# A change to a kernel

A Trainium2 kernel in raw Bass. Each change is traced through the code before it is run; then its result is given, and at the end why.

## The inputs

The reference program's inputs, by name, type and shape:

~~~text
x: float32 [8, 112, 256]
ctx_1024: float32 [8, 375, 256]
mask_BxS2_ik0: int32 [8, 375]
mask_BxS2_bk0: bool [8, 375]
mask_SxS2_bk1: bool [112, 375]
g_xattn: float32 [2]
g_ffn: float32 [2]
L0_xattn_w_q: float32 [256, 256]
L0_xattn_w_kv: float32 [256, 512]
L0_xattn_w_proj: float32 [256, 256]
L0_xattn_b_proj: float32 [256]
L0_xattn_g_x: float32 [256]
L0_xattn_b_x: float32 [256]
L0_xattn_g_kv: float32 [256]
L0_xattn_b_kv: float32 [256]
L0_ffn_clip_x: float32 [1]
L0_ffn_clip_down: float32 [1]
L0_ffn_w_gate: float32 [704, 256]
L0_ffn_w_up: float32 [704, 256]
L0_ffn_w_down: float32 [256, 704]
L1_xattn_Wq: float32 [256, 256]
L1_xattn_Wk: float32 [256, 256]
L1_xattn_Wv: float32 [256, 256]
L1_xattn_Wo: float32 [256, 256]
L1_xattn_bo: float32 [256]
L1_ffn_w_gate: float32 [704, 256]
L1_ffn_w_up: float32 [704, 256]
L1_ffn_w_down: float32 [256, 704]
~~~

## The kernel

This version passes the check below. Parts that the changes do not touch are left out, as marked.

~~~python
from contextlib import ExitStack
import concourse.bass as bass
from concourse import mybir
F32 = mybir.dt.float32
BF16 = mybir.dt.bfloat16
I32 = mybir.dt.int32
U32 = mybir.dt.uint32
U8 = mybir.dt.uint8
ALU = mybir.AluOpType
ACT = mybir.ActivationFunctionType
AX = mybir.AxisListType
NB, SQ, D = 8, 112, 256
SK, KC, KP = 375, 3, 125
H, HD = 16, 16
NF, FP, FC = 704, 768, 6
HALF = D // 128
GROUP = 4
NS = 3
STEPS = KC * (H // GROUP)
BLK = 16
WCOLS = FC * D
NBUF = 3
MW = -(-SK // 4)
EPS = 1e-5
QMAX = 127.0
SPLIT_TERMS = [(0, 0), (1, 0), (2, 0), (0, 1), (1, 1), (0, 2)]
ROWS_QK = HD * len(SPLIT_TERMS)
ROWS_S = ROWS_QK + 3
ROWS_T = ROWS_S + 3
# ... lines 30 to 32 left out
ROUND_INT = 1.5 * 2.0 ** 23
ROUND_FP4 = 2.0 ** 22
WHALF = FC * D // 2
# ... lines 36 to 38 left out
STAGE = {"T": "behind", "PV": "behind", "OUT": "behind", "S": "here", "A": "here", "K1": "ahead", "kh": "ahead",
# ... lines 40 to 42 left out
class Batch:
    def __init__(self, i, c):
        self.i, self.c = i, c
        self.n = i * NBUF + c
        self.buf = c % NBUF
        self.turn = i + c // NBUF
        self.reused = not isinstance(i, int) or c >= NBUF
    def shift(self, k):
        return Batch(self.i, self.c + k)
class Fp4Tiles:
    def __init__(self, step, steps, take, parts, n):
        self.step, self.steps, self.n = step, steps, n
        self.src, self.norm, self.const, self.grid = (take(parts, [n]) for _ in range(4))
# ... lines 56 to 59 left out
def steps(behind, here, ahead, far):
    exists = {"behind": behind, "here": here, "ahead": ahead, "far": far, "side": behind and far}
    for name in ORDER:
        kind = name.rstrip("0123456789")
        stage = STAGE.get(name, STAGE.get(kind, "side"))
        if exists[stage]:
            yield kind, int(name[len(kind):] or 0), stage
# ... lines 67 to 79 left out
def build_program(nc, a, out):
    ctx = ExitStack()
    with ctx:
        def sb(name, shape, dt=F32):
            return ctx.enter_context(nc.sbuf_tensor(name, shape, dt))
        def sem(name):
            return ctx.enter_context(nc.semaphore(name))
        psum = ctx.enter_context(nc.psum_tensor("psum", [128, 8, 512], F32))
        banks = [psum[:, i, :] for i in range(8)]
        s_bank, t_bank, pv_bank, prep = banks[0:3], banks[3:5], banks[5], banks[6:8]
        k_scr = nc.dram_tensor("k_scr", [NBUF, 3, D, SK], BF16).ap()
        q_scr = nc.dram_tensor("q_scr", [NBUF, 3, D, SQ], BF16).ap()
        keep_scr = nc.dram_tensor("keep_scr", [2, NB + 2, SK], BF16).ap()
        one_scr = nc.dram_tensor("one_scr", [2, H, SK], BF16).ap()
        fill_scr = nc.dram_tensor("fill_scr", [NB + 2, 3, SK], BF16).ap()
        x = sb("x", [SQ, NB + 1, D])
        ident = sb("ident", [128, 128])
        identb = sb("identb", [128, GROUP, 128], BF16)
# ... lines 98 to 102 left out
        x_stat = sb("x_stat", [SQ, NB, 6])
# ... lines 104 to 107 left out
        w_k = [sb(f"w_k{l}", [128, HALF, D]) for l in range(2)]
        w_v = [sb(f"w_v{l}", [128, HALF, D]) for l in range(2)]
# ... lines 110 to 112 left out
        w8 = [sb(f"w8_{n}", [128, WCOLS], BF16) for n in range(3)]
        wT1 = [sb(f"wT1_{n}", [128, WCOLS]) for n in range(3)]
        w8_max = sb("w8_max", [128, FC])
        w8_inv = sb("w8_inv", [128, FC])
# ... lines 117 to 123 stand in the diff
        w4_inv = sb("w4_inv", [128, WHALF // BLK])
        w4_tiny = sb("w4_tiny", [1, 2])
        ARENA = 27400
        arena = sb("arena", [128, ARENA])
        at = [0]
        def take(parts, dims, dt=F32):
            n = 1
            for d in dims:
                n *= d
            size = {F32: 1, I32: 1, U32: 1, BF16: 2, U8: 4}[dt]
            words = -(-n // size)
            words += words % 2
            v = arena[0:parts, at[0]:at[0] + words]
            at[0] += words
            assert at[0] <= ARENA, at[0]
            v = (v if dt == F32 else v.bitcast(dt))[:, 0:n]
            if len(dims) > 1:
                names = "abcd"[:len(dims)]
                v = v.rearrange(f"p ({' '.join(names)}) -> p {' '.join(names)}",
                                **{k: d for k, d in zip(names[1:], dims[1:])})
            return v
        craw = [take(128, [KC * D]) for _ in range(NBUF)]
        keepb = [take(128, [SK], BF16) for _ in range(NBUF)]
        xn = take(SQ, [D])
        ctxT0 = take(128, [HALF, SK])
        xT = take(128, [HALF, SQ])
        k32 = take(128, [HALF, SK])
        kr = take(128, [HALF, SK])
        kparts = take(128, [3, HALF, SK], BF16)
        q32 = take(128, [HALF, SQ])
# ... lines 154 to 162 stand in the diff
        oT = take(128, [GROUP, SQ])
        nmax = take(SQ, [H])
# ... lines 165 to 168 left out
        at[0] = PROLOGUE
# ... lines 170 to 176 left out
        m_int = take(NB + 2, [SK], I32)
        m_bytes = take(NB + 2, [MW], I32)
# ... lines 179 to 197 stand in the diff
        f_zq = take(SQ, [D])
        f_zT = take(128, [HALF, SQ])
# ... lines 200 to 203 left out
        x_loaded, ctx_loaded, small_loaded = sem("x_loaded"), [sem(f"ctx_loaded{i}") for i in range(2)], sem("small_loaded")
        w_o0_loaded = sem("w_o0_loaded")
        masks_loaded, w1_loaded = sem("masks_loaded"), sem("w1_loaded")
        ffn_w_loaded = [sem(f"ffn_w_loaded{l}") for l in range(2)]
        ident_ready, mask_rows_ready, mask_rows_stored = sem("ident_ready"), sem("mask_rows_ready"), sem("mask_rows_stored")
# ... lines 209 to 215 stand in the diff
        prologue_done, const_rows = sem("prologue_done"), [sem(f"const_rows{l}") for l in range(2)]
        const_step = sem("const_step")
        attn = []
        for l in range(2):
# ... lines 220 to 225 left out
                if l == 0 or n not in ("ctx_normed", "cT_mm", "cT0_ready", "cT1_ready")})
            for n in ("ctx_loaded", "rows_loaded"):
# ... lines 228 to 234 stand in the diff
        block = ctx.enter_context(nc.Block())
        @block.sync
        def _(sp):
# ... lines 238 to 248 left out
            sp.dma_start(one_scr[0], m_one).then_inc(one_stored, 16)
            sp.dma_start(one_scr[1], m_zero).then_inc(one_stored, 16)
            sp.wait_ge(mask_rows_ready, 1)
# ... lines 252 to 257 stand in the diff
                    if b.reused and l == 0:
# ... lines 259 to 278 stand in the diff
                                     q_scr[b.buf, part].rearrange("(h d) n -> d h n", d=HD)
                                     ).then_inc(s["rows_loaded"][b.buf], 16)
# ... lines 281 to 326 stand in the diff
            sp.wait_ge(y_stored, 16 * NB)
        @block.gpsimd
        def _(pool):
# ... lines 330 to 339 left out
            for l in range(2):
                s = attn[l]
                if l == 0:
                    pool.memset(w4_tiny[:, :], 0.0).then_inc(w4_ready, 1)
                    pool.wait_ge(prologue_done, 1)
                    pool.wait_ge(mask_rows_stored, 32)
# ... lines 346 to 355 stand in the diff
                    pool.wait_ge(s[resid], b.n + 1)
                    if b.reused or b.c:
                        pool.wait_ge(s[stored], b.n * 48)
                    pool.tensor_tensor(parts[:, 2], rest, parts[:, 1], ALU.subtract).then_inc(s[low], 1)
                def prepare(b):
                    split(b, q32, qparts, qr, "qh_ready", "qr_ready", "qm_ready", "ql_ready", "q_stored")
                    split(b, k32, kparts, kr, "kh_ready", "kr_ready", "km_ready", "kl_ready", "k_stored")
                def iteration(b, behind, here, ahead, far):
# ... lines 364 to 368 left out
                    if quantise_weights:
                        w = w4[b.c - 1][:, bass.ds(b.i * WHALF, WHALF)]
                        blocks, wide = w.rearrange("p (r n) -> p r n", n=BLK), [128, WHALF // BLK, BLK]
# ... lines 372 to 381 left out
                        pool.tensor_tensor(w, w4_const[:, :], w, ALU.subtract).then_inc(w4_pool, 1)
                        pool.wait_ge(w4_pool, b.n * 3)
# ... lines 384 to 391 stand in the diff
                    pool.wait_ge(g1["zT_mm"], m)
                pool.tensor_tensor(f_z.blocks(f_zq), f_z.blocks(f_z.grid), f_z.scale.unsqueeze(2).to_broadcast(f_z.wide), ALU.mult
# ... lines 394 to 410 left out
        def _(act):
# ... lines 412 to 418 left out
            for n, (dst, src) in enumerate(((lt[3][0:SQ, 0:NB], lt[2][0:SQ, 0:NB]), (lt[3][0:SQ, 0:NB], lt[2][0:SQ, 0:NB]),
                                            (lt[3][0:KP, :], lt[2][0:KP, :]))):
# ... lines 421 to 429 stand in the diff
                        act.activation(xT, bank[:, 0:HALF * SQ].rearrange("p (f n) -> p f n", f=HALF), ACT.Copy
                                       ).then_inc(s["xT_ready"], 1)
                    elif kind == "X" and l == 0:
                        act.wait_ge(s["cT_mm"], m.n * 2 + k + 1)
                        act.activation(ctxT0[:, k, :], bank[:, 0:SK], ACT.Copy).then_inc(s[f"cT{k}_ready"], 1)
                    elif kind == "Q":
                        act.wait_ge(s["q_mm"], m.n + 1)
                        if m.reused or m.c:
                            act.wait_ge(s["ql_ready"], m.n)
                        for f in range(HALF):
# ... lines 440 to 446 stand in the diff
                                       bank[0:KP, 0:D].rearrange("p (h d) -> p h d", h=H), ACT.Copy).then_inc(s["v_ready"], 1)
                    elif kind in ("kh", "qh"):
                        src, parts, name, halves = (k32, kparts, "k", HALF) if kind == "kh" else (q32, qparts, "q", HALF)
                        act.wait_ge(s[name + "32_ready"], (m.n + 1) * halves)
                        if m.reused or m.c:
                            act.wait_ge(s[name + "_stored"], m.n * 48)
                        act.activation(parts[:, 0], src, ACT.Copy).then_inc(s[name + "h_ready"], 1)
                    elif kind in ("km", "qm"):
                        src, parts, name = (kr, kparts, "k") if kind == "km" else (qr, qparts, "q")
                        act.wait_ge(s[name + "r_ready"], m.n + 1)
                        act.activation(parts[:, 1], src, ACT.Copy).then_inc(s[name + "m_ready"], 1)
# ... lines 458 to 464 stand in the diff
                            act.activation(nmT, s_bank[A_BANK][0:3 * H, :].bitcast(BF16)[:, 0:SQ], ACT.Copy).then_inc(s["nmT_ready"], 1)
                        elif kind == "T":
                            act.wait_ge(s["t_mm"], t.n * STEPS + k + 1)
                            act.activation(pr[k % 3], t_bank[k % 2][0:KP, 0:GROUP * SQ], ACT.Exp).then_inc(s["p_ready"], 1)
                        elif kind == "W" and k == 1 and l == 0:
                            act.wait_ge(w4_pool, b.n * 3 - 2)
                            act.wait_ge(ffn_w_loaded[1], 48)
# ... lines 472 to 490 stand in the diff
            act.activation(zT[:, 0, :], banks[0].bitcast(BF16)[:, 0:NB * SQ], ACT.Copy).then_inc(g0["zT0_ready"], 1)
            for n in range(2 * FC):
                act.wait_ge(g0["gate_mm"], n + 1)
                if n >= 2:
# ... lines 495 to 500 stand in the diff
            act.wait_ge(var_ready, 6)
# ... lines 502 to 526 left out
        def _(dve):
            count = [0]
            def chain(instruction):
                instruction.then_inc(step, 1)
                count[0] += 1
                dve.wait_ge(step, count[0])
# ... lines 533 to 595 left out
            def quantise_int8(n):
# ... lines 597 to 607 left out
                chain(last)
                chain(dve.tensor_scalar(w, w, -QMAX - 1.0, ROUND_INT, ALU.max, ALU.add))
# ... lines 610 to 616 stand in the diff
                            dve.wait_ge(s["kl_ready"], m.n)
                        dve.wait_ge(s["ctx_loaded"][m.buf], (m.turn + 1) * 32)
                        dve.scalar_tensor_tensor(k32[:, k, :], prep[BANK_OF[kind][k]][:, 0:SK], b_k[l][:, k:k + 1], keepb[m.buf],
                                                 ALU.add, ALU.mult).then_inc(s["k32_ready"], 1)
# ... lines 621 to 634 left out
                def iteration(b, behind, here, ahead, far):
                    t, m = b.shift(-1), b.shift(1)
                    for kind, k, stage in steps(behind, here, ahead, far):
# ... lines 638 to 696 left out
                        elif kind == "OUT":
                            dve.wait_ge(s["out_mm"], t.n + 1)
# ... lines 699 to 704 stand in the diff
                dve.memset(gm[0:1, 14:15], 0.0).then_inc(s["x_done"], 1)
# ... lines 706 to 726 stand in the diff
            def global_max(n, parts, scale_of, scale, inverse):
                dve.wait_ge(g0["colT_mm"], n + 1)
                dve.tensor_reduce(gm[0:1, 1:2], prep[1][0:1, 0:parts], AX.X, ALU.max).then_inc(g0["max_ready"], 1)
                dve.wait_ge(g0["bc_mm"], n + 1)
# ... lines 731 to 737 stand in the diff
            dve.tensor_reduce(gm[0:SQ, 0:1], z, AX.XY, ALU.max, apply_absolute_value=True).then_inc(g0["col_ready"], 1)
            global_max(0, SQ, gates[:, 4:5], gm[:, 2:3], gm[:, 3:4])
# ... lines 740 to 747 left out
            dve.tensor_copy(gm[0:1, 13:14], gm[0:1, 2:3]).then_inc(g0["diag_ready"], 1)
# ... lines 749 to 751 left out
            for n in range(2 * FC):
                f, hf = divmod(n, 2)
# ... lines 754 to 761 left out
            dve.tensor_reduce(gm[:, 0:1], gm[:, 4:4 + FC], AX.X, ALU.max).then_inc(g0["col_ready"], 1)
            global_max(1, 128, gates[:, 5:6], gm[:, 10:11], gm[:, 11:12])
            chain(dve.tensor_scalar(gm[:, 12:13], gm[:, 10:11], gates[:, 2:3], None, ALU.mult))
            dve.wait_ge(g0["sd_mm"], 1)
# ... lines 766 to 781 stand in the diff
                return x[:, bass.ds(b, 1), :].rearrange("p a n -> p (a n)")
            def quantise(chains, b, behind):
                done = {q.step: 0 for q, _ in chains}
# ... lines 785 to 848 left out
        def _(pe):
# ... lines 850 to 858 left out
            for kk in range(HALF):
# ... lines 860 to 875 stand in the diff
                    elif kind == "X" and l == 0:
                        if k == 0:
                            pe.wait_ge(s["ctx_normed"], m.n * KC + KC)
                            if m.reused or m.c:
                                pe.wait_ge(s["v_ready"], m.n * KC - 1)
                        else:
                            pe.wait_ge(s["cT0_ready"], m.n + 1)
                        for c in range(KC):
                            last = pe.transpose(bank[:, c * KP:(c + 1) * KP], craw[m.buf][0:KP, c * D + k * 128:c * D + k * 128 + 128], ident[0:KP, 0:KP])
                        last.then_inc(s["cT_mm"], 1)
                    elif kind == "Q":
                        pe.wait_ge(s["xT_ready"], m.n + 1)
                        for f in range(HALF):
                            for kk in range(HALF):
                                last = pe.matmul(bank[:, f * SQ:(f + 1) * SQ], w_q[l][:, kk, f * 128:f * 128 + 128], xT[:, kk, :],
# ... lines 891 to 904 stand in the diff
                        if k == 0:
                            pe.wait_ge(s["k32_ready"], (m.n + 1) * HALF)
# ... lines 907 to 913 stand in the diff
                    t, m = b.shift(-1), b.shift(1)
                    for kind, k, stage in steps(behind, here, ahead, far):
# ... lines 916 to 919 left out
                        elif kind == "S":
# ... lines 921 to 931 left out
                            dst = s_bank[k % NS][0:SQ, 0:SK]
# ... lines 933 to 948 left out
                        elif kind == "PV":
                            c, g = divmod(k, H // GROUP)
                            pe.wait_ge(s["p_ready"], t.n * STEPS + k + 1)
                            if k == 0:
                                pe.wait_ge(s["o_ready"], t.n + 1)
                                pe.wait_ge(s["v_ready"], (t.n + 1) * KC)
                            for j in range(GROUP):
                                last = pe.matmul(pv_bank[32 * j:32 * j + 32, g * SQ:(g + 1) * SQ], vx[t.buf][:, c, GROUP * g + j, :],
                                                 pr[k % 3][:, j * SQ:(j + 1) * SQ], start=c == 0 and g == 0, stop=c == KC - 1,
# ... lines 958 to 963 stand in the diff
                            for g in range(GROUP):
                                last = pe.matmul(s_bank[OUT_BANK][0:SQ, 0:D], oT[:, g, :], w_o[l][:, g, :], start=g == 0, stop=g == GROUP - 1)
                            last.then_inc(s["out_mm"], 1)
                        elif stage in ("ahead", "far"):
                            prep_step(kind, k, m if stage == "ahead" else b.shift(2))
                if l:
# ... lines 970 to 980 stand in the diff
                pe.transpose(prep[1][0:1, 0:parts], gm[0:parts, 0:1], ident[0:parts, 0:parts]).then_inc(g0["colT_mm"], 1)
                pe.wait_ge(g0["max_ready"], n + 1)
# ... lines 983 to 1001 stand in the diff
                    last = pe.transpose(banks[kk].bitcast(BF16)[:, b * SQ:(b + 1) * SQ], zq[:, b, kk * 128:kk * 128 + 128],
                                        identb[0:SQ, 0, 0:SQ])
                last.then_inc(g0["zT_mm"], 1)
            pe.wait_ge(g0["diag_ready"], 1)
# ... lines 1006 to 1011 left out
            for n in range(2 * FC):
                f, hf = divmod(n, 2)
                if n >= 3:
                    pe.wait_ge(g0["h_ready"], n - 2)
                for w, name, off in ((0, "gate_mm", 0), (1, "up_mm", 1)):
                    for kk in range(HALF):
# ... lines 1018 to 1026 stand in the diff
                    last = pe.matmul(banks[b % 4][0:SQ, 0:D], hq[:, f, b * SQ:(b + 1) * SQ], wT0[2][:, f * D:(f + 1) * D],
                                     start=f == 0, stop=f == FC - 1)
                last.then_inc(g0["down_mm"], 1)
# ... lines 1030 to 1036 left out
            def ffn_iteration(b, behind, here, ahead, far):
# ... lines 1038 to 1058 left out
                if behind:
                    pe.wait_ge(g1["hT_ready"], 2 * b)
                    for f in range(FC):
                        last = pe.matmul(banks[7][0:SQ, 0:D], f_hT[:, f, :], wT1[2][:, f * D:(f + 1) * D], start=f == 0, stop=f == FC - 1)
# ... lines 1063 to 1081 stand in the diff
    from concourse.bass_utils import run_bass_kernel_spmd
    v = {k: np.asarray(t) for k, t in inputs.items()}
# ... lines 1084 to 1124 left out
~~~

## The check

Each version is built for the chip and then run in the instruction-level simulator with its race detector on. The run must end, and the outputs must be finite and agree with the reference within bounds. A version can fail by a data race, a semaphore race, a deadlock, NaN or inf, wrong values, a read of memory that it has not written, or a refusal by the build. The simulator fills memory that was never written with NaN and refuses most reads of bytes that still belong to an earlier tile.

## Change 1, to the kernel above

~~~diff
--- before.py
+++ after.py
@@ -117,7 +117,7 @@
         s_w0 = [sb(f"s_w0_{n}", [128, FC]) for n in range(3)]
         maskqk = sb("maskqk", [SQ, SK], BF16)
         carrier = sb("carrier", [1, NS])
-        gm = sb("gm", [128, 16])
+        gm = sb("gm", [128, 20])
         w4 = [sb(f"w4_{n}", [128, WCOLS]) for n in range(3)]
         w4_const = sb("w4_const", [128, WHALF])
         w4_scale = sb("w4_scale", [128, WHALF // BLK])
@@ -154,9 +154,13 @@
         qr = take(128, [HALF, SQ])
         qparts = take(128, [3, HALF, SQ], BF16)
         PROLOGUE = at[0]
-        kx = [take(128, [H, SK], BF16) for _ in range(NBUF)]
-        qx = [take(128, [H, SQ], BF16) for _ in range(NBUF)]
-        vx = [take(KP, [KC, H, 2 * HD]) for _ in range(NBUF)]
+        kx, qx, vx = [None] * NBUF, [None] * NBUF, [None] * NBUF
+        for i in (0, 2, 1):
+            kx[i] = take(128, [H, SK], BF16)
+            qx[i] = take(128, [H, SQ], BF16)
+            vx[i] = take(KP, [KC, H, 2 * HD])
+            if i == 0:
+                FFN = at[0]
         pr = [take(KP, [GROUP * SQ]) for _ in range(3)]
         rden = take(128, [GROUP * SQ])
         rdup = take(128, [GROUP * SQ])
@@ -179,19 +183,23 @@
         m_keep = take(NB + 2, [SK])
         m_rows = take(NB + 2, [5, SK], BF16)
         mqk_bytes = take(SQ, [MW], I32)
-        at[0] = 0
+        at[0] = FFN
+        wT0 = [take(128, [WCOLS], BF16) for n in range(3)]
+        assert at[0] <= FFN + H * SK // 2
+        at_z = at[0]
         z = take(SQ, [NB, D])
         zr = take(SQ, [NB, D])
+        at[0] = at_z
+        hT = take(128, [FC, NB * SQ])
+        at_z = at[0]
         zq = take(SQ, [NB, D], BF16)
+        at[0] = at_z
+        hq = take(128, [FC, NB * SQ], BF16)
         zT = take(128, [HALF, NB * SQ], BF16)
-        hT = take(128, [FC, NB * SQ])
-        hr = take(128, [FC, NB * SQ])
-        hq = take(128, [FC, NB * SQ], BF16)
         sil = [take(128, [NB * SQ // 2]) for _ in range(2)]
         yt = [take(SQ, [D]) for _ in range(2)]
         sd_bc = take(SQ, [D])
         diag = take(128, [HALF, 128])
-        wT0 = [take(128, [WCOLS], BF16) for n in range(3)]
         at[0] = 0
         f_z = Fp4Tiles("zstep", Z_STEPS, take, SQ, D)
         f_h = Fp4Tiles("hstep", H_STEPS, take, SQ, NF)
@@ -209,7 +217,8 @@
         step = sem("vector_step")
         gexp_ready, var_ready, std_ready = sem("gexp_ready"), sem("var_ready"), sem("std_ready")
         w0_scaled, bias_mm, bias_ready = sem("w0_scaled"), sem("bias_mm"), sem("bias_ready")
-        wq_ready, wT_mm, wT_ready = sem("wq_ready"), sem("wT_mm"), sem("wT_ready")
+        wq_ready = sem("wq_ready")
+        wT_mm, wT_ready = [sem(f"wT_mm{l}") for l in range(2)], [sem(f"wT_ready{l}") for l in range(2)]
         one_row, one_stored, ones_beside_v = sem("one_row"), sem("one_stored"), [sem(f"ones_beside_v{l}") for l in range(2)]
         w4_step, w4_scaled, w4_abs, w4_const_ready = sem("w4_step"), sem("w4_scaled"), sem("w4_abs"), sem("w4_const_ready")
         w4_pool, w4_ready = sem("w4_pool"), sem("w4_ready")
@@ -228,7 +237,7 @@
                 attn[l][n] = [sem(f"{n}{i}_{l}") for i in range(NBUF)]
         g0 = {n: sem(f"ffn0_{n}") for n in ("col_ready", "colT_mm", "max_ready", "bc_mm", "zq_ready", "zT_mm",
                                             "zT0_ready", "zT1_ready", "gate_mm", "up_mm", "sil_ready", "h_ready", "hq_ready",
-                                            "down_mm", "y_done", "diag_ready", "sd_mm")}
+                                            "down_mm", "y_done", "diag_ready", "sd_mm", "hclip_ready", "hq_rest_ready")}
         g1 = {n: sem(f"ffn1_{n}") for n in ("pad_ready", "zstep", "zq_ready", "zT_mm", "zT_ready", "gate_mm", "up_mm", "sil_ready",
                                             "hstep", "habs_ready", "hqa_ready", "hqb_ready", "hT_mm", "hT_ready", "down_mm", "y_ready")}
         y_stored = sem("y_stored")
@@ -252,6 +261,29 @@
             sp.dma_start(keep_scr.rearrange("l b n -> b l n"), m_rows[:, 0:2, :]).then_inc(mask_rows_stored, 16)
             sp.dma_start(fill_scr, m_rows[:, 2:5, :]).then_inc(mask_rows_stored, 16)
             sp.wait_ge(mask_rows_stored, 32)
+            def load_context(l, b):
+                s = attn[l]
+                src = a["ctx_T" if l else "ctx_n"][bass.ds(b.n, 1)].rearrange("a p n -> p (a n)")
+                dst = craw[b.buf][:, 0:HALF * SK] if l else craw[b.buf][0:KP, :]
+                sp.dma_start(dst, src).then_inc(s["ctx_loaded"][b.buf], 16)
+                sp.dma_start(keepb[b.buf], keep_scr[l, bass.ds(b.n, 1), :].to_broadcast([128, SK])
+                             ).then_inc(s["ctx_loaded"][b.buf], 16)
+            def store_keys(s, b):
+                for part, split in enumerate(("kh_ready", "km_ready", "kl_ready")):
+                    sp.wait_ge(s[split], b.n + 1)
+                    sp.dma_start(k_scr[b.buf, part].rearrange("(f p) n -> p f n", f=HALF),
+                                 kparts[:, part]).then_inc(s["k_stored"], 16)
+            def place_keys(s, b):
+                sp.wait_ge(s["k_stored"], (b.n + 1) * 48)
+                for g, (_, part) in enumerate(SPLIT_TERMS):
+                    sp.dma_start(kx[b.buf][HD * g:HD * g + HD],
+                                 k_scr[b.buf, part].rearrange("(h d) n -> d h n", d=HD)
+                                 ).then_inc(s["rows_loaded"][b.buf], 16)
+            def constant_rows(l, i):
+                sp.dma_start(kx[i][ROWS_QK:ROWS_T], one_scr[0:1].to_broadcast(
+                    [ROWS_T - ROWS_QK, H, SK])).then_inc(const_rows[l], 16)
+                sp.dma_start(qx[i][ROWS_QK:ROWS_T], one_scr[l:l + 1, :, 0:SQ].to_broadcast(
+                    [ROWS_T - ROWS_QK, H, SQ])).then_inc(const_rows[l], 16)
             for l in range(2):
                 s = attn[l]
                 def load(b):
@@ -259,20 +291,13 @@
                         sp.wait_ge(s["k32_ready"], (b.n - 2) * HALF)
                     elif b.reused:
                         sp.wait_ge(s["v_mm"], (b.n - 2) * KC)
-                    src = a["ctx_T" if l else "ctx_n"][bass.ds(b.n, 1)].rearrange("a p n -> p (a n)")
-                    dst = craw[b.buf][:, 0:HALF * SK] if l else craw[b.buf][0:KP, :]
-                    sp.dma_start(dst, src).then_inc(s["ctx_loaded"][b.buf], 16)
-                    sp.dma_start(keepb[b.buf], keep_scr[l, bass.ds(b.n, 1), :].to_broadcast([128, SK])
-                                 ).then_inc(s["ctx_loaded"][b.buf], 16)
-                def spread(b):
+                    load_context(l, b)
+                def store_queries(b):
                     for part, split in enumerate(("qh_ready", "qm_ready", "ql_ready")):
                         sp.wait_ge(s[split], b.n + 1)
                         sp.dma_start(q_scr[b.buf, part].rearrange("(f p) n -> p f n", f=HALF),
                                      qparts[:, part]).then_inc(s["q_stored"], 16)
-                    for part, split in enumerate(("kh_ready", "km_ready", "kl_ready")):
-                        sp.wait_ge(s[split], b.n + 1)
-                        sp.dma_start(k_scr[b.buf, part].rearrange("(f p) n -> p f n", f=HALF),
-                                     kparts[:, part]).then_inc(s["k_stored"], 16)
+                def place_queries(b):
                     sp.wait_ge(s["q_stored"], (b.n + 1) * 48)
                     for g, (part, _) in enumerate(SPLIT_TERMS):
                         sp.dma_start(qx[b.buf][HD * g:HD * g + HD],
@@ -281,46 +306,57 @@
                     if l == 0:
                         sp.dma_start(kx[b.buf][ROWS_QK:ROWS_S], fill_scr[bass.ds(b.n, 1)].rearrange("a r n -> r a n")
                                      .to_broadcast([3, H, SK])).then_inc(s["rows_loaded"][b.buf], 16)
-                    sp.wait_ge(s["k_stored"], (b.n + 1) * 48)
-                    for g, (_, part) in enumerate(SPLIT_TERMS):
-                        sp.dma_start(kx[b.buf][HD * g:HD * g + HD],
-                                     k_scr[b.buf, part].rearrange("(h d) n -> d h n", d=HD)
-                                     ).then_inc(s["rows_loaded"][b.buf], 16)
+                def spread(b):
+                    store_queries(b)
+                    store_keys(s, b)
+                    place_queries(b)
+                    place_keys(s, b)
                 def iteration(b, behind, here, ahead, far):
                     if far:
                         load(b.shift(3))
                     if ahead:
                         spread(b.shift(1))
+                    if here and not ahead and l == 0:
+                        for n in range(NB, NB + 2):
+                            sp.wait_ge(s["ctx_loaded"][n % NBUF], (n // NBUF + 1) * 32)
+                        sp.wait_ge(s["k32_ready"], NB * HALF + 1)
+                        for n in range(NBUF):
+                            load_context(1, Batch(0, n))
                     if here:
                         sp.wait_ge(s["nmT_ready"], b.n + 1)
                         for part in range(3):
                             sp.dma_start(qx[b.buf][ROWS_S + part:ROWS_S + part + 1],
                                          nmT[part * H:(part + 1) * H, :]).then_inc(s["nmx_loaded"], 16)
-                if l:
-                    sp.wait_ge(g0["y_done"], NB)
-                load(Batch(0, 0))
-                load(Batch(0, 1))
-                load(Batch(0, 2))
                 if l == 0:
+                    for n in range(NBUF):
+                        load(Batch(0, n))
                     for n in range(3):
                         sp.dma_start(wT1[n][:, :], a[f"ffn0_{n}"]).then_inc(ffn_w_loaded[0], 16)
                     sp.wait_ge(one_stored, 32)
                     sp.wait_ge(prologue_done, 1)
-                for i in range(NBUF):
-                    sp.dma_start(kx[i][ROWS_QK:ROWS_T], one_scr[0:1].to_broadcast(
-                        [ROWS_T - ROWS_QK, H, SK])).then_inc(const_rows[l], 16)
-                    sp.dma_start(qx[i][ROWS_QK:ROWS_T], one_scr[l:l + 1, :, 0:SQ].to_broadcast(
-                        [ROWS_T - ROWS_QK, H, SQ])).then_inc(const_rows[l], 16)
+                    constant_rows(l, 0)
+                else:
+                    sp.wait_ge(attn[0]["t_mm"], (NB - 1) * STEPS)
+                    constant_rows(l, 0)
+                    store_keys(s, Batch(0, 0))
+                    place_keys(s, Batch(0, 0))
+                    sp.wait_ge(g0["y_done"], NB)
+                constant_rows(l, 1)
+                constant_rows(l, 2)
                 if l == 0:
                     for t, n in ((w_q[1], "w_q1"), (w_k[1], "w_k1"), (w_v[1], "w_v1"), (w_o[1], "w_o1")):
                         sp.dma_start(t[:, :, :], a[n]).then_inc(w1_loaded, 16)
                     for n in range(3):
                         sp.dma_start(w4[n][:, :], a[f"ffn1_{n}"]).then_inc(ffn_w_loaded[1], 16)
                 sp.wait_ge(const_rows[l], 16 * 2 * NBUF)
-                spread(Batch(0, 0))
+                if l == 0:
+                    spread(Batch(0, 0))
+                else:
+                    store_queries(Batch(0, 0))
+                    place_queries(Batch(0, 0))
                 pipeline(sp, iteration)
-                for n in range(NB, NB + 2):
-                    sp.wait_ge(s["ctx_loaded"][n % NBUF], (n // NBUF + 1) * 32)
+            for n in range(NB, NB + 2):
+                sp.wait_ge(attn[1]["ctx_loaded"][n % NBUF], (n // NBUF + 1) * 32)
             with sp.Fori(0, NB) as b:
                 sp.wait_ge(g1["y_ready"], b + 1)
                 sp.dma_start(out[:, bass.ds(b, 1), :], f_o[:, bass.ds(b, 1), :]).then_inc(y_stored, 16)
@@ -346,10 +382,10 @@
                     pool.wait_ge(one_stored, 32)
                 else:
                     pool.wait_ge(g0["y_done"], NB)
-                for i in range(NBUF):
+                for i in range(l, NBUF):
                     pool.memset(vx[i][:, :, :, HD:], 1.0).then_inc(const_step, 1)
                 pool.memset(nparts, 0.0).then_inc(ones_beside_v[l], 1)
-                def split(b, whole, parts, rest, high, resid, mid, low, stored):
+                def split(b, whole, parts, rest, high, resid, mid, low, stored, s=s):
                     pool.wait_ge(s[high], b.n + 1)
                     pool.tensor_tensor(rest, whole, parts[:, 0], ALU.subtract).then_inc(s[resid], 1)
                     pool.wait_ge(s[mid], b.n + 1)
@@ -384,8 +420,15 @@
                         carry()
                         pool.tensor_tensor(blocks, blocks, w4_scale[:, :].unsqueeze(2).to_broadcast(wide), ALU.mult
                                            ).then_inc(w4_ready, 1)
-                prepare(Batch(0, 0))
+                if l == 0:
+                    prepare(Batch(0, 0))
+                else:
+                    split(Batch(0, 0), q32, qparts, qr, "qh_ready", "qr_ready", "qm_ready", "ql_ready", "q_stored")
                 pipeline(pool, iteration)
+                if l == 0:
+                    pool.wait_ge(s["kl_ready"], NB)
+                    pool.wait_ge(s["k_stored"], NB * 48)
+                    split(Batch(0, 0), k32, kparts, kr, "kh_ready", "kr_ready", "km_ready", "kl_ready", "k_stored", attn[1])
             def rescale_z(m, first):
                 pool.wait_ge(g1["zstep"], (m + 1) * Z_STEPS)
                 if not first:
@@ -421,9 +464,17 @@
                 act.wait_ge(var_ready, n + 1)
                 act.activation(dst, src, ACT.Sqrt).then_inc(std_ready, 1)
             act.wait_ge(bias_ready, 1)
+            def copy_weights(layer):
+                for n, (m, lo, cols, bank, _) in enumerate(weight_units(layer)):
+                    act.wait_ge(wT_mm[layer], n + 1)
+                    if layer == 0:
+                        act.activation(wT0[m][:, lo:lo + cols], banks[bank].bitcast(BF16)[:, 0:cols], ACT.Copy).then_inc(wT_ready[layer], 1)
+                    else:
+                        act.activation(wT1[m][:, lo:lo + cols], banks[bank][:, 0:cols], ACT.Copy).then_inc(wT_ready[layer], 1)
             def attention(l):
                 s = attn[l]
-                def prep_step(kind, k, m):
+                def prep_step(kind, k, m, l=l):
+                    s = attn[l]
                     bank = prep[BANK_OF.get(kind, (0,) * 4)[k]]
                     if kind == "QX":
                         act.wait_ge(s["xT_mm"], m.n + 1)
@@ -440,7 +491,7 @@
                             act.activation(q32[:, f, :], bank[:, f * SQ:(f + 1) * SQ], ACT.Identity, bias=b_q[l][:, f:f + 1],
                                            scale=float(HD) ** -0.5).then_inc(s["q32_ready"], 1)
                     elif kind == "V":
-                        if k == 0 and m.c == 0:
+                        if k == 0 and m.c == l:
                             act.wait_ge(ones_beside_v[l], 1)
                         act.wait_ge(s["v_mm"], m.n * KC + k + 1)
                         act.activation(vx[m.buf][:, k, :, 0:HD],
@@ -458,7 +509,12 @@
                 def iteration(b, behind, here, ahead, far):
                     t, m = b.shift(-1), b.shift(1)
                     for kind, k, stage in steps(behind, here, ahead, far):
-                        if kind == "A":
+                        if kind == "OUT" and l == 0 and not here:
+                            act.wait_ge(s["k_stored"], NB * 48)
+                            for name, j in (("kh", 0), ("V", 0), ("V", 1), ("V", 2), ("km", 0)):
+                                prep_step(name, j, Batch(0, 0), 1)
+                            copy_weights(0)
+                        elif kind == "A":
                             act.wait_ge(s["nmT_mm"], b.n + 1)
                             if b.reused or b.c:
                                 act.wait_ge(s["nmx_loaded"], b.n * 48)
@@ -472,19 +528,10 @@
                             act.activation(w4_const[:, :], w4[b.c - 1][:, bass.ds(b.i * WHALF, WHALF)], ACT.Abs).then_inc(w4_abs, 1)
                         elif stage in ("ahead", "far"):
                             prep_step(kind, k, m if stage == "ahead" else b.shift(2))
-                for c in range(2):
-                    for kind, k, stage in steps(False, False, c == 1, False):
-                        prep_step(kind, k, Batch(0, 0))
-                    for kind, k, stage in steps(False, False, False, True):
-                        prep_step(kind, k, Batch(0, c))
+                for kind, k, m in first_steps(l):
+                    prep_step(kind, k, m)
                 pipeline(act, iteration)
             attention(0)
-            for n, (layer, m, lo, cols, src) in enumerate(weight_units()):
-                act.wait_ge(wT_mm, n + 1)
-                if layer == 0:
-                    act.activation(wT0[m][:, lo:lo + cols], banks[n % 7].bitcast(BF16)[:, 0:cols], ACT.Copy).then_inc(wT_ready, 1)
-                else:
-                    act.activation(wT1[m][:, lo:lo + cols], banks[n % 7][:, 0:cols], ACT.Copy).then_inc(wT_ready, 1)
             act.wait_ge(var_ready, 4)
             act.activation(lt[3][0:SQ, 0:NB], lt[2][0:SQ, 0:NB], ACT.Sqrt).then_inc(std_ready, 1)
             act.wait_ge(g0["zT_mm"], 1)
@@ -495,6 +542,11 @@
                     act.wait_ge(g0["h_ready"], n - 1)
                 act.activation(sil[n % 2], banks[2 * (n % 3)][:, 0:NB * SQ // 2], ACT.Silu,
                                scale=s_w0[0][:, n // 2:n // 2 + 1]).then_inc(g0["sil_ready"], 1)
+            copy_weights(1)
+            for q in range(1, 4):
+                cols = slice(q * 2 * SQ, (q + 1) * 2 * SQ)
+                act.wait_ge(g0["hclip_ready"], q)
+                act.activation(hq[:, :, cols], hT[:, :, cols], ACT.Copy, bias=-ROUND_INT).then_inc(g0["hq_rest_ready"], 1)
             act.wait_ge(var_ready, 5)
             act.activation(lt[3][0:SQ, 0:NB], lt[2][0:SQ, 0:NB], ACT.Sqrt).then_inc(std_ready, 1)
             attention(1)
@@ -610,7 +662,8 @@
                 dve.tensor_scalar(w8[n][:, :], w, ROUND_INT, None, ALU.subtract).then_inc(wq_ready, 1)
             def attention(l):
                 s = attn[l]
-                def prep_step(kind, k, m):
+                def prep_step(kind, k, m, l=l):
+                    s = attn[l]
                     if kind == "K":
                         dve.wait_ge(s["k_mm"], m.n * HALF + k + 1)
                         if m.reused or m.c:
@@ -699,6 +752,13 @@
                             xt = x[:, bass.ds(t.n, 1), :].rearrange("p a n -> p (a n)")
                             dve.scalar_tensor_tensor(xt, s_bank[OUT_BANK][0:SQ, 0:D], gates[0:SQ, l:l + 1], xt,
                                                      ALU.mult, ALU.add).then_inc(s["x_done"], 1)
+                            dve.wait_ge(s["x_done"], t.n + 2)
+                            dve.memset(gm[0:1, 14:15], 0.0)
+                            dve.bn_stats(x_stat[:, bass.ds(t.n, 1), :].rearrange("p a n -> p (a n)"), xt)
+                            if l == 0 and here and not ahead:
+                                dve.wait_ge(s["k32_ready"], NB * HALF + 1)
+                                for j in range(HALF):
+                                    prep_step("K", j, Batch(0, 0), 1)
                         elif stage in ("ahead", "far"):
                             prep_step(kind, k, m if stage == "ahead" else b.shift(2))
                 dve.memset(gm[0:1, 15:16], 0.0).then_inc(s["o_ready"], 1)
@@ -706,21 +766,15 @@
                 for c in range(2):
                     for k in range(1 + KC):
                         normalise(Batch(0, c), k)
-                for c in range(2):
-                    for kind, k, stage in steps(False, False, c == 1, False):
-                        prep_step(kind, k, Batch(0, 0))
-                    if c == 1 and l == 0:
+                for kind, k, m in first_steps(l):
+                    if kind == "X" and k == 0 and m.c == 1 and l == 0:
                         quantise_int8(0)
-                    for kind, k, stage in steps(False, False, False, True):
-                        prep_step(kind, k, Batch(0, c))
+                    prep_step(kind, k, m)
                 if l == 0:
                     quantise_int8(1)
                 pipeline(dve, iteration)
-            def token_norms(done, count, n_std):
-                dve.wait_ge(done, count)
-                for b in range(NB):
-                    last = dve.bn_stats(x_stat[:, b, :], x[:, b, :])
-                chain(last)
+            def token_norms(n_std):
+                chain(dve.memset(gm[0:1, 12 + n_std:13 + n_std], 0.0))
                 moments(x_stat[:, :, :], SQ, NB, ln_m[:, 0:NB], ve)
                 dve.wait_ge(std_ready, n_std)
                 chain(dve.reciprocal(ln_r[:, 0:NB], lt[3][0:SQ, 0:NB]))
@@ -731,7 +785,7 @@
                 chain(dve.tensor_scalar(scale, prep[1][:, 1:2], scale_of, 1.0 / QMAX, ALU.mult, ALU.mult))
                 chain(dve.reciprocal(inverse, scale))
             attention(0)
-            token_norms(attn[0]["x_done"], NB + 1, 4)
+            token_norms(4)
             for b in range(NB):
                 last = dve.tensor_scalar(z[:, b, :], x[:, b, :], ln_m[:, b:b + 1], ln_r[:, b:b + 1], ALU.subtract, ALU.mult)
             chain(last)
@@ -766,16 +820,24 @@
             dve.tensor_scalar(sd_bc, banks[6][0:SQ, 0:D], gm[0:SQ, 12:13], None, ALU.mult)
             for q in range(4):
                 cols = slice(q * 2 * SQ, (q + 1) * 2 * SQ)
-                chain(dve.tensor_scalar(hr[:, :, cols], hT[:, :, cols], gm[:, 11:12], QMAX, ALU.mult, ALU.min))
-                chain(dve.tensor_scalar(hT[:, :, cols], hr[:, :, cols], -QMAX - 1.0, ROUND_INT, ALU.max, ALU.add))
-                dve.tensor_scalar(hq[:, :, cols], hT[:, :, cols], ROUND_INT, None, ALU.subtract).then_inc(g0["hq_ready"], 1)
+                chain(dve.tensor_scalar(hT[:, :, cols], hT[:, :, cols], gm[:, 11:12], QMAX, ALU.mult, ALU.min))
+                last = dve.tensor_scalar(hT[:, :, cols], hT[:, :, cols], -QMAX - 1.0, ROUND_INT, ALU.max, ALU.add)
+                if q:
+                    last.then_inc(g0["hclip_ready"], 1)
+                else:
+                    chain(last)
+                    dve.tensor_scalar(hq[:, :, cols], hT[:, :, cols], ROUND_INT, None, ALU.subtract).then_inc(g0["hq_ready"], 1)
             for b in range(NB):
                 dve.wait_ge(g0["down_mm"], b + 1)
                 chain(dve.tensor_tensor(yt[b % 2], banks[b % 4][0:SQ, 0:D], sd_bc, ALU.mult))
                 dve.tensor_tensor(x[:, b, :], x[:, b, :], yt[b % 2], ALU.add).then_inc(g0["y_done"], 1)
-            token_norms(g0["y_done"], NB, 5)
+                if b:
+                    dve.bn_stats(x_stat[:, b - 1, :], x[:, b - 1, :])
+            dve.wait_ge(g0["y_done"], NB)
+            dve.bn_stats(x_stat[:, NB - 1, :], x[:, NB - 1, :])
+            token_norms(5)
             attention(1)
-            token_norms(attn[1]["x_done"], NB + 1, 6)
+            token_norms(6)
             dve.memset(f_hq, 0.0).then_inc(g1["pad_ready"], 1)
             dve.wait_ge(g1["pad_ready"], 1)
             def tokens(b):
@@ -860,16 +922,31 @@
                 last = pe.matmul(banks[1][0:32, 0:D], bv_col[:, kk, :], w_raw[:, kk, 3 * D:4 * D], start=kk == 0, stop=kk == HALF - 1)
             last.then_inc(bias_mm, 1)
             pe.wait_ge(ident_ready, 5)
+            def transpose_weights(layer, first, last_unit):
+                units = list(weight_units(layer))
+                for n in range(first, last_unit):
+                    m, lo, cols, bank, blocks = units[n]
+                    reuse = 4 if layer == 0 else 6
+                    if n >= reuse:
+                        pe.wait_ge(wT_ready[layer], n - reuse + 1)
+                    for j, c in enumerate(blocks):
+                        if layer == 0:
+                            last = pe.transpose(banks[bank].bitcast(BF16)[:, 128 * j:128 * j + 128], w8[m][:, c:c + 128], identb[:, 0, :])
+                        else:
+                            last = pe.transpose(banks[bank][:, 128 * j:128 * j + 128], w4[m][:, c:c + 128], ident[:, :])
+                    last.then_inc(wT_mm[layer], 1)
             def attention(l):
                 s = attn[l]
-                def ctxT(m):
-                    return craw[m.buf][:, 0:HALF * SK].rearrange("p (f n) -> p f n", f=HALF) if l else ctxT0
-                def prep_step(kind, k, m):
+                def prep_step(kind, k, m, l=l):
+                    s = attn[l]
+                    ctxT = craw[m.buf][:, 0:HALF * SK].rearrange("p (f n) -> p f n", f=HALF) if l else ctxT0
                     bank = prep[BANK_OF.get(kind, (0,) * 4)[k]]
                     if kind == "QX":
                         pe.wait_ge(s["xn_ready"], m.n + 1)
                         if m.reused or m.c:
                             pe.wait_ge(s["v_ready"], m.n * KC)
+                        elif l:
+                            pe.wait_ge(s["v_ready"], KC)
                         for f in range(HALF):
                             last = pe.transpose(bank[:, f * SQ:(f + 1) * SQ], xn[:, f * 128:f * 128 + 128], ident[0:SQ, 0:SQ])
                         last.then_inc(s["xT_mm"], 1)
@@ -891,14 +968,16 @@
                                                  start=kk == 0, stop=kk == HALF - 1)
                         last.then_inc(s["q_mm"], 1)
                     elif kind == "K":
-                        if k == 1:
+                        if l and not m.reused and m.c == 0:
+                            pe.wait_ge(s["ctx_loaded"][m.buf], 32)
+                        elif k == 1:
                             pe.wait_ge(s["q32_ready"], (m.n + 1) * HALF)
                         elif l == 0:
                             pe.wait_ge(s["cT1_ready"], m.n + 1)
                         else:
                             pe.wait_ge(s["ctx_loaded"][m.buf], (m.turn + 1) * 32)
                         for kk in range(HALF):
-                            last = pe.matmul(bank[:, 0:SK], w_k[l][:, kk, k * 128:k * 128 + 128], ctxT(m)[:, kk, :],
+                            last = pe.matmul(bank[:, 0:SK], w_k[l][:, kk, k * 128:k * 128 + 128], ctxT[:, kk, :],
                                              start=kk == 0, stop=kk == HALF - 1)
                         last.then_inc(s["k_mm"], 1)
                     elif kind == "V":
@@ -907,7 +986,7 @@
                         elif k == 2:
                             pe.wait_ge(s["v_ready"], m.n * KC + 1)
                         for kk in range(HALF):
-                            last = pe.matmul(bank[0:KP, 0:D], ctxT(m)[:, kk, k * KP:(k + 1) * KP], w_v[l][:, kk, :],
+                            last = pe.matmul(bank[0:KP, 0:D], ctxT[:, kk, k * KP:(k + 1) * KP], w_v[l][:, kk, :],
                                              start=kk == 0, stop=kk == HALF - 1)
                         last.then_inc(s["v_mm"], 1)
                 def iteration(b, behind, here, ahead, far):
@@ -958,6 +1037,19 @@
                                                  skip_group_check=True)
                             last.then_inc(s["pv_mm"], 1)
                         elif kind == "OUT":
+                            if l == 0 and here and not ahead:
+                                pe.wait_ge(w1_loaded, 64)
+                                pe.wait_ge(s["k32_ready"], NB * HALF + 1)
+                                pe.wait_ge(s["v_ready"], NB * KC)
+                                for j in range(HALF):
+                                    prep_step("K", j, Batch(0, 0), 1)
+                            if l == 0 and not here:
+                                for j in range(KC):
+                                    prep_step("V", j, Batch(0, 0), 1)
+                                pe.wait_ge(wq_ready, 3)
+                                pe.wait_ge(s["nmT_ready"], NB)
+                                pe.wait_ge(attn[1]["v_ready"], KC)
+                                transpose_weights(0, 0, 6)
                             pe.wait_ge(s["o_ready"], t.n + 2)
                             if not here:
                                 pe.wait_ge(s["x_done"], b.n)
@@ -970,11 +1062,8 @@
                     pe.wait_ge(w1_loaded, 64)
                 else:
                     pe.wait_ge(w0_scaled, 2 * 3)
-                for c in range(2):
-                    for kind, k, stage in steps(False, False, c == 1, False):
-                        prep_step(kind, k, Batch(0, 0))
-                    for kind, k, stage in steps(False, False, False, True):
-                        prep_step(kind, k, Batch(0, c))
+                for kind, k, m in first_steps(l):
+                    prep_step(kind, k, m)
                 pipeline(pe, iteration)
             def global_max(n, parts):
                 pe.wait_ge(g0["col_ready"], n + 1)
@@ -983,19 +1072,8 @@
                 pe.matmul(prep[1][:, 1:2], ones[0:1, :], gm[0:1, 1:2], start=True, stop=True).then_inc(g0["bc_mm"], 1)
             attention(0)
             pe.wait_ge(attn[0]["x_done"], NB + 1)
-            pe.wait_ge(wq_ready, 3)
-            pe.wait_ge(w4_ready, 7)
-            for n, (layer, m, lo, cols, blocks) in enumerate(weight_units()):
-                if n >= 7:
-                    pe.wait_ge(wT_ready, n - 6)
-                for j, c in enumerate(blocks):
-                    if layer == 0:
-                        last = pe.transpose(banks[n % 7].bitcast(BF16)[:, 128 * j:128 * j + 128], w8[m][:, c:c + 128], identb[:, 0, :])
-                    else:
-                        last = pe.transpose(banks[n % 7][:, 128 * j:128 * j + 128], w4[m][:, c:c + 128], ident[:, :])
-                last.then_inc(wT_mm, 1)
+            pe.wait_ge(wT_ready[0], 6)
             global_max(0, SQ)
-            pe.wait_ge(wT_ready, len(list(weight_units())))
             pe.wait_ge(g0["zq_ready"], 1)
             for kk in range(HALF):
                 for b in range(NB):
@@ -1018,9 +1096,17 @@
                         last = pe.matmul(banks[2 * (n % 3) + off][:, 0:NH], wT0[w][:, kk * FP + f * 128:kk * FP + f * 128 + 128],
                                          zT[:, kk, hf * NH:(hf + 1) * NH], start=kk == 0, stop=kk == HALF - 1)
                     last.then_inc(g0[name], 1)
+            pe.wait_ge(w4_ready, 7)
+            pe.wait_ge(g0["h_ready"], 2 * FC - 1)
+            transpose_weights(1, 0, 4)
             global_max(1, 128)
+            transpose_weights(1, 4, 11)
+            pe.wait_ge(wT_ready[1], 11)
             for b in range(NB):
-                pe.wait_ge(g0["hq_ready"], b // 2 + 1)
+                if b < 2:
+                    pe.wait_ge(g0["hq_ready"], 1)
+                else:
+                    pe.wait_ge(g0["hq_rest_ready"], b // 2)
                 if b >= 4:
                     pe.wait_ge(g0["y_done"], b - 3)
                 for f in range(FC):
@@ -1063,19 +1149,27 @@
                     last.then_inc(g1["down_mm"], 1)
             transpose_z(0)
             tiles_pipeline(pe, ffn_iteration)
-def weight_units():
-    for l in range(2):
-        for m in range(3):
-            per = 6 if l == 0 else 3 if m < 2 else 4
-            blocks = []
-            if m < 2:
-                for kk in range(HALF):
-                    blocks += [f * D + kk * 128 for f in range(FC)]
-            else:
-                for f in range(FC):
-                    blocks += [hf * FP + f * 128 for hf in range(HALF)]
-            for u in range(0, len(blocks), per):
-                yield l, m, u * 128, per * 128, blocks[u:u + per]
+def first_steps(l):
+    for stages in ((False, False, False, True), (False, False, True, False)):
+        for kind, k, _ in steps(*stages):
+            if l == 0 or kind not in ("K", "kh", "km", "V"):
+                yield kind, k, Batch(0, 0)
+    for kind, k, _ in steps(False, False, False, True):
+        yield kind, k, Batch(0, 1)
+def weight_units(layer):
+    n = 0
+    for m in range(3):
+        per = 6 if layer == 0 else 3 if m < 2 else 4
+        blocks = []
+        if m < 2:
+            for kk in range(HALF):
+                blocks += [f * D + kk * 128 for f in range(FC)]
+        else:
+            for f in range(FC):
+                blocks += [hf * FP + f * 128 for hf in range(HALF)]
+        for u in range(0, len(blocks), per):
+            yield m, u * 128, per * 128, (0, 1, 6, 7)[n % 4] if layer == 0 else n % 6, blocks[u:u + per]
+            n += 1
 def kernel(**inputs):
     import numpy as np
     import concourse.bacc as bacc
~~~

### Trace

1. Hunks in order.
- `gm` grows to 20 columns.
- Operand slots are taken in order 0, 2, 1, with `FFN` marked after slot 0.
- FFN0 buffers start at `FFN`: `wT0` first, `hT` over `z`/`zr`, `hq` over `zq`; `hr` is gone.
- `wT_mm`/`wT_ready` become one per layer; `hclip_ready` and `hq_rest_ready` are new.
- SP is split into helpers. Layer-1 contexts load in layer 0's last "here" iteration; slot 0's layer-1 keys are placed before `y_done`.
- Pool skips `vx[0]` in layer 1 and splits layer-1 batch-0 keys early.
- ACT runs kh, V, km early, copies weights per layer, and makes three quarters of `hq`.
- DVE evicts early K and computes `bn_stats` in OUT and in the down loop.
- PE runs early K and V, and transposes weights in banks 0,1,6,7 or n%6.
- `first_steps` and `weight_units(layer)` are new.

2. Arena words. craw 2304, keepb 564, xn 256, ctxT0 750, xT 224, k32 750, kr 750, kparts 1126, q32 224, qr 224, qparts 336 give PROLOGUE = 7508. A slot is 3000 + 896 + 1536 = 5432, so FFN = 12940. Relative to FFN: `wT0` 0..2304 (the assert allows 3000), z/zr to 6400, hT 2304..7680, zq 7680..8704, hq to 10368, zT to 11264, sil to 12160, yt to 12672, sd_bc to 12928, diag to 13184. The end is 26124, below 27400. The attention total is a permutation of the old one. `gm` itself grows by 16 bytes per partition.

3. Does `wT0` hit a live operand? It lies in `kx[2]`. Slot 2 serves batches 2 and 5; its writer is the drain after batch 7. Batch 5's matmuls finished long before on PE, whose matmuls complete in order. Slot 0 (last batch 6) is under no FFN0 buffer, so early keys and values survive there.

4. hT over z. DVE reads z and zr for zq, PE transposes zq, and gate/up matmuls need zT. An h write follows those matmuls, so z is dead. hq over zq: zq's reader is `zT_mm`'s transpose, finished before any gate product. The regions hT and hq do not meet.

5. Layer-1 context load in b=7. SP waits `ctx_loaded` for batches 8 and 9, then `k32_ready >= 17`. Layer 0 produces 16 evictions plus K0 of batch 8, exactly 17. K0(8) needs `cT1_ready`, hence the transposes from `craw[2]`, and its eviction is the last reader of `keepb[2]`; K1(7)'s read of `keepb[1]` comes earlier. The batch 9 load into `craw[0]` has landed by its own wait. The three new loads overwrite dead bytes.

6. Early K on PE in b=7, before OUT(6). It waits `w1_loaded` 64, `k32_ready` 17, `v_ready` 24, then `ctx_loaded` 32. The new first branch drops the `q32_ready` wait for k=1. Could Q(8) still be in that bank while ACT reads it? ACT's eviction of Q(8) belongs to iteration 6; PE has already waited in iteration 7 for `p_ready` of batch 6's last PV, made by a later ACT instruction. ACT is strict FIFO, so Q(8) is out.

7. DVE eviction of early K. `kl_ready` is skipped for Batch(0,0). The last readers of `k32` are batch 7's split; K0(8) already waited `kl_ready >= 8`, and DVE waits `k32_ready` 17. DVE evicts OUT(6) before waiting on layer-1 `k_mm`, while PE issued K before OUT(6), and the `o_ready` that PE then waits for is raised earlier on DVE. No cycle.

8. Drain. ACT waits `k_stored` 8*48 = 384, satisfied by batch 7's stores in iteration 6, so `kparts` is free. PE V0 waits layer-1 `k32_ready` 2; V2 waits `v_ready` 1. ACT order kh, V0, V1, V2, km: V depends on PE only; km needs `kr_ready` from Pool, which has `kh_ready`. Pool's `s=s` default is overridden by `attn[1]`. `vx[0]` was last read by PV(6), earlier on PE than V0. The ones columns stay; `m.c == l` moves the layer-1 wait to batch 1, the first re-filled slot.

9. SP then waits `t_mm >= 7*STEPS`: T(6) is done, so `kx[0]`, `qx[0]` and the reads of `k_scr[0]` are finished. Constant rows 96..102 and key rows 0..96 are disjoint. `rows_loaded[0]` still gets six key and six query DMAs.

10. Weight transposes, layer 0: six units, banks 0,1,6,7,0,1, 1536 bytes each. Unit 4 waits `wT_ready` 1, unit 5 waits 2. Banks 0/1 are covered by `nmT_ready` 8 for the score readers, banks 6/7 by `v_ready` 3 and `k32_ready`. The value of `OUT_BANK` is left out; it could be 0 or 1. That cannot be decided here.

11. Layer 1: 4+4+3 = 11 units. Units 0..3 use banks 0..3 after `h_ready` 11, which frees pairs 0/1 and 2/3. Units 4 and 5 follow `global_max(1)`, whose `col_ready` follows the last h, so banks 4/5 are free. Unit 6 waits `wT_ready` 1. Bank 6 (sd) and bank 7 (max) are untouched. ACT's silu loop ends before its copies.

12. Down phase. q=0 is chained and written by DVE; q=1..3 raise `hclip_ready` 1,2,3. ACT writes hq with Copy and a constant bias; the ScalarE affine is one fused fp32 step, and `hT` holds ROUND_INT plus a small integer, so subtracting ROUND_INT is exact. PE waits: b=0,1 `hq_ready` 1; b=2,3 rest 1; b=6,7 rest 3. ACT reaches these after 11 weight copies that need no `hq`. No cycle.

13. Statistics. `x_done` gets 1 from the memset, so after x of batch t it is t+2, matching the wait. In the down loop at b, the mult for b is chained after the add for b-1, so `bn_stats` of b-1 reads finished data; b=7 waits `y_done` 8. The last `bn_stats` is followed by a chained memset of gm columns 16, 17, 18, in bounds and otherwise unused; the Trainium skill's VectorE page says one intervening op removes the stale read.

14. `first_steps(1)` skips K, kh, km, V only for batch 0; batch 1's K0 stays. QX(0) waits `v_ready` 3. Layer-1 `k32_ready` is 2 before K0(1), which waits `kl_ready` 1 on DVE. Counts line up. `quantise_int8(0)` fires at batch 1's X0, which is "far" because K0 needs it.

15. Forecast: no printed line yields a fault. The riskiest new access is the drain's transposes into banks 0,1,6,7, closed by `pe.wait_ge(s["nmT_ready"], NB)` and `pe.wait_ge(attn[1]["v_ready"], KC)`, with the unseen `OUT_BANK` as remaining doubt. The version is expected to pass.

Verdict before the run: it passes the check (chance of passing: 77 in 100).

### Result

The version failed with a data race.

~~~text
PsumBankConflict: PSUM bank conflict (core 0): Activation READ(psum) and the earlier PE WRITE(psum) both use PSUM bank 6, partitions 0-31, and nothing orders them: the earlier instruction is PE instruction #1348 and engine Activation is only synchronized with PE instructions through #1346.
Prior Instruction I-5429 :  PE Matmult out=[dt.float32@psum_set+3184:[[4096, 128], [1, 112]]] in=[dt.float32@ident_set:[[128, 112], [1, 112]], dt.float32@arena_set+2996:[[27400, 112], [1, 128]]] start_tensor_calc=True stop_tensor_calc=True is_transpose=True tile_size=(128, 128) tile_position=(0, 0)  update:S[xT_mm_1]++1
Current Instruction I-1449 : ACT Activation wait:S[q_mm_1]>=1 out=[dt.float32@arena_set+6724:[[27400, 128], [1, 112]]] in=[dt.float32@psum_set+3072:[[4096, 128], [1, 112]], dt.float32@b_q1_set:[[2, 128], [1, 1]], 0.25, 0] func=ActivationFunctionType.Identity  update:S[q32_ready_1]++1
~~~

## Trying a fix

ACT's wait on `q_mm_1` at 1 and its read at psum 3072 mark it as the eviction of layer 1's `Q` for batch 0, from bank 6. The earlier PE write at 3184 is bank 6, column 112. Its input, arena 2996, is `xn` (2304 + 564 = 2868) plus 128, and it raises `xT_mm_1`. So it is the second transpose of `QX` for batch 1. ACT knows PE through #1346, likely the last `Q` matmul, while this transpose is #1348. `QX` guards the bank with `pe.wait_ge(s["v_ready"], m.n * KC)`, which is 3. Formerly batch 0's `V` evictions followed `Q` in ACT's order. The skip in `first_steps` and the early `V` let that count arrive before `Q`. A repair can make `QX` wait for the previous batch's two `q32_ready` increments. Inside `QX`, this restores the lost edge without giving up the early work.

~~~diff
--- before.py
+++ after.py
@@ -946,4 +946,5 @@
                         if m.reused or m.c:
                             pe.wait_ge(s["v_ready"], m.n * KC)
+                            pe.wait_ge(s["q32_ready"], m.n * HALF)
                         elif l:
                             pe.wait_ge(s["v_ready"], KC)
~~~

Batch 1's `QX` now waits for `q32_ready` 2, raised by both reads of bank 6. PE has already issued that `Q`, and ACT needs nothing from the later `QX` to evict it, so no cycle arises. In other batches the usual order of `Q` before `V` already implies the wait. `v_ready` still covers the early values. The remaining risk is a fault later in layer 1 that this stop hid, since its placement and constant-row order also changed. Chance of passing: 85 in 100.

The patched version passed the check.

The run confirms that the added wait closes the reported race, and the check found no second fault behind it; the patched version was not run on a chip. The patch cures the fault and keeps the early keys and values. It gives up only the overlap of batch 1's `QX` with the unfinished `Q` eviction. Elsewhere the wait is redundant: `V` already waits for both `k32_ready`, and `K` for `q32_ready`. That #1346 is the last `Q` matmul was a guess.

## Why change 1 failed

A wait guards a bank only while its count implies that the bank's last reader has finished. Before the change, the third V copy came after the `Q` copies on ACT, a strict FIFO, and that protected `QX`. DVE's `xn_ready` does not depend on ACT having evicted `Q`.

A chip would be harmed. The Trainium skill's PSUM page says a TensorE write and a ScalarE read of one bank and quadrant at once raise `PSUM_COLLISION` and spoil the read. Even without a same-cycle collision, the `f` = 1 transpose can overwrite q before ACT reads it.

The trace in hindsight. Step 14 went wrong. It wrote "QX(0) waits `v_ready` 3" and "Counts line up", and never tested batch 1's `QX`, whose wait is also 3. It checked that the threshold could be met, not that meeting it still implied that the bank was free.

Step 8 had already placed batch 0's V copies in the drain. With `kind not in ("K", "kh", "km", "V")` in `first_steps`, that left no PE wait on an ACT copy issued after `Q`(0) between `Q`(0) and `QX`(1). The shared bank could be suspected but not proved: both kinds take `prep[BANK_OF.get(kind, (0,) * 4)[k]]`, while the contents of `BANK_OF` are left out. The message confirms it.

Step 15 named the drain transposes as the riskiest access, and the message does not concern them; the patched version passed with them unchanged. Its forecast that the version would pass was false: the printed `QX` wait together with `first_steps(1)` leaves the bank unguarded once `Q` and `QX` share it, and the message shows that they do.

To carry over. When steps that raise a counter are moved ahead of others, revisit every wait on that counter: a threshold may already be met and no longer imply that the engine's other work, such as its reads of the same PSUM bank, has finished.
